# A change to a kernel

A Trainium2 kernel in raw Bass for eight cores. Each change is traced through the code before it is run; then its result is given, and at the end why.

## The inputs

From the reference program:

~~~python
kernel_name = 'mk_adj_preln_d2_adj_r2_b9fc50'
~~~

The reference program's inputs, by name, type and shape, before any split over the cores:

~~~text
x: float32 [8, 1024, 128]
adj: float32 [8, 1024, 1024]
L0_gnn_fc_w: float32 [128, 1024]
L0_gnn_fc_b: float32 [1024]
L0_gnn_q_w: float32 [128, 1]
L0_gnn_q_b: float32 [1]
L0_gnn_k_w: float32 [128, 1]
L0_gnn_k_b: float32 [1]
L0_gnn_fp_w: float32 [1024, 128]
L0_gnn_fp_b: float32 [128]
L1_gnn_w_se: float32 [3, 128]
L1_gnn_b_se: float32 [3]
L1_gnn_conv1_w: float32 [128, 128, 1]
L1_gnn_bn1_g: float32 [128]
L1_gnn_bn1_b: float32 [128]
L1_gnn_bn1_m: float32 [128]
L1_gnn_bn1_v: float32 [128]
L1_gnn_conv2_w: float32 [128, 128, 17]
L1_gnn_bn2_g: float32 [128]
L1_gnn_bn2_b: float32 [128]
L1_gnn_bn2_m: float32 [128]
L1_gnn_bn2_v: float32 [128]
L1_gnn_w_msg: float32 [128, 128]
L1_gnn_b_msg: float32 [128]
L1_gnn_w_ih: float32 [384, 256]
L1_gnn_b_ih: float32 [384]
L1_gnn_w_hh: float32 [384, 128]
L1_gnn_b_hh: float32 [384]
~~~

## The kernel

This version passes the check below. Parts that the changes do not touch are left out, as marked.

~~~python
import math
from contextlib import ExitStack
import numpy as np
import concourse.bass as bass
from concourse import mybir
F32 = mybir.dt.float32
F32R = mybir.dt.float32r
ALU = mybir.AluOpType
ACT = mybir.ActivationFunctionType
AX = mybir.AxisListType
CORES = 8
P = 128
N, D, H, S = 1024, 128, 8, 3
T = N // P
HALF = N // 2
QUARTER = N // 4
# ... lines 17 to 22 stand in the diff
HALF_SPAN = (1.0 - SLOPE) / 2
WARM_UP = (18, 4)
RING = 16
R_ROWS = 2
PARTS = ((0, 5), (5, T))
FIRST_PARTS = ((0, T // 2), (T // 2, T))
JOBS = [(0, *part) for part in FIRST_PARTS] + [(h, 0, T) for h in range(1, H - 2)] + [(h, *part) for part in PARTS for h in (H - 2, H - 1)]
JOB_OF_HEAD = [[job[0] for job in JOBS].index(h) for h in range(H)]
JOBS_DONE = (len(JOBS) - 2, len(JOBS))
ROWS_PROD, ROWS_SQ_N, ROWS_SQ_M = (0, 4), (32, 2), (64, 2)
FEATURES = 96
SIDE_ROWS = 4 * S + 4
# ... lines 35 to 40 stand in the diff
for _name, _cols in (("kq_w", 2), ("ident", P), ("fcb", H), ("qk_b", 2), ("bn", 8), ("b_gate", 6), ("b_dist", 2),
                     ("dist_scale", 2), ("minus_lo", 2), ("fp_b", D), ("b_msg", D)):
    VEC[_name] = (_at, _at + _cols)
# ... lines 44 to 51 left out
RAW_COLS = TAPS * D + 6 * D
def build(nc, x, adj_t_in, fc_t_in, fp_in, vecs_in, late_in, raw_in, out, r_dram):
    with ExitStack() as ctx:
        def sb(name, shape, dt=F32):
            return ctx.enter_context(nc.sbuf_tensor(name, shape, dt))
        def sem(name):
            return ctx.enter_context(nc.semaphore(name))
        with nc.sbuf_tensor("ring", [P, RING, N], F32) as ring, nc.sbuf_tensor("adj_t", [P, T, N], F32) as adj_t, \
# ... lines 60 to 72 stand in the diff
        h1_hi, h1_lo = sb("h1_hi", [P, T * W], F32R), sb("h1_lo", [P, T * W], F32R)
        with nc.sbuf_tensor("values2", [P, T, W], F32) as values2, nc.sbuf_tensor("values3", [P, T, W], F32) as values3:
            pass
        dist_l, dist_r = sb("dist_l", [P, T * W], F32R)[:, 0:N], sb("dist_r", [P, T * W], F32R)[:, 0:N]
        values += [values2, values3]
        with nc.sbuf_tensor("r_row0", [P, N], F32) as r_row0:
            pass
        feat = sb("feat", [P, 4 * SIDE, T], F32R)
        r_row = [r_row0, sb("r_row1", [P, N])]
        w_msg_dist, b_msg_dist = sb("w_msg_dist", [P, MSG_COLS]), sb("b_msg_dist", [P, MSG_COLS])
# ... lines 83 to 104 left out
        ones = sb("ones", [P, P])
        minus_half = sb("minus_half", [P, T])
        bn_aff = sb("bn_aff", [P, 2, 2])
        bn_tmp = sb("bn_tmp", [P, 2, 2])
        b_gate = sb("b_gate", [P, 3])
        with nc.sbuf_tensor("fc_t", [P, H, D], F32) as fc_t, nc.sbuf_tensor("fp", [P, H, D], F32) as fp:
            pass
        conv2_hi = sb("conv2_hi", [P, TAPS, D], F32R)
        conv2_lo = sb("conv2_lo", [P, TAPS, D], F32R)
        w_hh_hi = sb("w_hh_hi", [P, 3 * D], F32R)
# ... lines 115 to 125 stand in the diff
        h1 = layer1[:, 1, :].rearrange("p (t d) -> p t d", t=T)
        h1_t = layer1[:, 2, :]
        raw = layer1[:, :, :].rearrange("p k n -> p (k n)")[:, 0:RAW_COLS]
        taps_raw, ih_raw = raw[:, 0:TAPS * D], raw[:, TAPS * D:RAW_COLS]
# ... lines 130 to 142 stand in the diff
        ln = []
        for i in range(2):
# ... lines 145 to 158 left out
        banks = ctx.enter_context(nc.psum_tensor("banks", [P, 8, HALF], F32))
        def bank_pair(i):
            return banks[:, i:i + 2, :].rearrange("p c n -> p (c n)")
        o_ps = [banks[:, 0:3, :], banks[:, 3:6, :]]
        slot_b = bank_pair(6)
        q0_ps = bank_pair(1)
        w_kq_ps, bias_ps = banks[:, 5, :].rearrange("p (h c) -> p h c", h=H), banks[:, 4, 0:H]
        w_first_ps = banks[:, 0, 0:2 * D]
        kt_ps, km_ps = banks[0:H, 0, 2 * P:3 * P], banks[:, 0, 3 * P:3 * P + H]
        kqv_ps = banks[:, 3:6, 0:3 * (KQ + D)].rearrange("p b (k c) -> p b k c", k=3)
# ... lines 169 to 180 stand in the diff
                         (slice(HALF + QUARTER, N), banks[:, 1, 0:QUARTER])]
        def first_values(t):
# ... lines 183 to 198 left out
        split_hi_ready, split_ready, pads_ready = sem("split_hi_ready"), sem("split_ready"), sem("pads_ready")
# ... lines 200 to 211 left out
        z_ready, values_ready = sem("z_ready"), sem("values_ready")
        h0_hi_ready, h0_split = sem("h0_hi_ready"), sem("h0_split")
        w_val_hi_ready, w_val_split = sem("w_val_hi_ready"), sem("w_val_split")
        tile_filled, tile_used = sem("tile_filled"), sem("tile_used")
        rden_ready, head_added, y_ready = sem("rden_ready"), sem("head_added"), sem("y_ready")
        x_half_ready, y_tanh_ready, x1_ready = sem("x_half_ready"), sem("y_tanh_ready"), sem("x1_ready")
        h1_turned, h1_t_ready = sem("h1_turned"), sem("h1_t_ready")
        h1_biased_ready = sem("h1_biased_ready")
        x1_turned, x1_t_ready = sem("x1_turned"), sem("x1_t_ready")
# ... lines 221 to 224 left out
        feat_turned, dist_ready = sem("feat_turned"), sem("dist_ready")
        conv1_product, conv_raw_ready = sem("conv1_product"), sem("conv_raw_ready")
        conv_filled, conv_hi_ready, conv_lo_ready = sem("conv_filled"), sem("conv_hi_ready"), sem("conv_lo_ready")
        msg_product, msg_added, msg_ready = sem("msg_product"), sem("msg_added"), sem("msg_ready")
        dist_product, kern_ready, masked_ready = sem("dist_product"), sem("kern_ready"), sem("masked_ready")
# ... lines 230 to 235 stand in the diff
        w_hh_hi_ready, w_hh_split = sem("w_hh_hi_ready"), sem("w_hh_split")
        gate_h_product, gate_r_product = sem("gate_h_product"), sem("gate_r_product")
# ... lines 238 to 243 left out
        def block(buf, t):
            return buf[:, t * P:(t + 1) * P]
        def half(buf, i):
            return buf[:, i * HALF:(i + 1) * HALF]
        def tile_slot(j, t):
            return (T * j + t) % RING
        def token_columns(part):
            return slice(PARTS[part][0] * P, PARTS[part][1] * P)
        def pieces(part):
            a, b = PARTS[part][0] * P, PARTS[part][1] * P
# ... lines 254 to 261 stand in the diff
            return T * 2 * (h // 2) + T * (t // (T // 2)) + 2 * (t % (T // 2)) + h % 2 + 1
        blk = ctx.enter_context(nc.Block())
        def load_x(eng, part):
            span = slice(*LN_PARTS[0][part])
            eng.dma_start(x_in[:, span, :], x[:, span, :]).then_inc(x_loaded[part], 16)
        @blk.sync
        def _(sp):
# ... lines 269 to 284 left out
            for i, (cols, _) in enumerate(gate_z_pieces):
                sp.wait_ge(out_ready, i + 1)
                sp.dma_start(out[:, cols], out_t[:, cols]).then_inc(out_stored[i], 16)
# ... lines 288 to 290 left out
        def _(pool):
            pool.memset(ones[:, :], 1.0).then_inc(consts_ready, 1)
            pool.memset(minus_half[:, :], -0.5).then_inc(consts_ready, 1)
            def rstd(layer, part):
                s, span = ln[layer], slice(*LN_PARTS[layer][part])
                pool.wait_ge(s["s_mv"], part + 1)
                pool.tensor_scalar(s["var"][:, span], s["mv"][:, span, 1], EPS, None, ALU.add).then_inc(s["s_var"], 1)
# ... lines 298 to 304 left out
            pool.tensor_scalar(wq_rep[:, :], ones[:, :], w_kq[:, H:H + 1], None, ALU.mult).then_inc(wq_rep_ready, 1)
            pool.wait_ge(vecs_loaded[0], 16)
# ... lines 307 to 315 stand in the diff
            pool.tensor_scalar(feat[:, :, :], ones[:, 0:T][:, None, :].to_broadcast([P, 4 * SIDE, T]), 0.0, None, ALU.mult)\
                .then_inc(feat_clear, 1)
            pool.wait_ge(feat_clear, 1)
# ... lines 319 to 324 stand in the diff
            pool.wait_ge(h1_hi_ready, 1)
            pool.tensor_tensor(h1_lo[:, 0:N], h1_t[:, :], h1_hi[:, 0:N].bitcast(F32), ALU.subtract).then_inc(h1_split, 1)
        @blk.tensor
        def _(pe):
            pe.wait_ge(consts_ready, 1)
            for i in range(sum(WARM_UP)):
                if i == WARM_UP[0]:
                    pe.wait_ge(ln[0]["s_mv"], 2)
                pe.matmul(block(slot_b, 0), ones[:, :], ones[:, :], start=True, stop=True)
# ... lines 334 to 347 left out
            def other_value_weights():
                pe.wait_ge(values_ready, 2 * T)
# ... lines 350 to 361 left out
            def pair_values(k):
# ... lines 363 to 365 left out
                cols = slice(k // 2 * 2 * D, (k // 2 + 1) * 2 * D)
# ... lines 367 to 373 left out
            def spread_q0(i):
                cols = slice(i * N // 4, (i + 1) * N // 4)
# ... lines 376 to 415 left out
            def turn_h1(part):
                pe.wait_ge(ln[1]["s_out"], part + 1)
                if part == 0:
                    pe.wait_ge(values_ready, T * H)
                a, b = PARTS[part]
                for t in range(a, b):
                    last = pe.transpose(block(h1_turn_ps[part], t - a), h1[:, t, :], ident)
                last.then_inc(h1_turned, 1)
            def attend(j, side):
                h, first, end = JOBS[j]
                if j >= 2:
                    pe.wait_ge(head_added, j - 1)
                for t in range(T):
# ... lines 429 to 436 left out
                    last.then_inc(tile_used, 1)
# ... lines 438 to 453 left out
            def messages(part):
                pe.wait_ge(h1_t_ready, part + 1)
                for a, b, g in MSG_GROUPS[part]:
                    for t in range(a, b):
                        last = pe.matmul(msg_banks[g][:, t - a, :], block(h1_t, t), w_msg_dist[:, :], start=True, stop=True)
                    last.then_inc(msg_product, 1)
            def first_conv(part):
                if part == 1:
                    pe.wait_ge(conv_hi_ready, 1)
                project(conv1_ps, conv1_w, part, P, conv1_product)
            def turn_features(part):
                pe.wait_ge(feat_clear, 2)
                pe.wait_ge(feat_ready, part + 1)
                a, b = PARTS[part]
                for t in range(a, b):
# ... lines 469 to 491 stand in the diff
            def distances(m):
                if m == 0:
                    pe.wait_ge(dist_ready, 4)
                elif m == 1:
                    pe.wait_ge(conv_hi_ready, 2)
                else:
                    pe.wait_ge(kern_ready, m - 1)
                for i in range(2):
                    rows = slice(i * SIDE, i * SIDE + SIDE_ROWS)
                    last = pe.matmul(half(dist_ps[m % 2], i), block(dist_l, m)[rows, :], half(dist_r, i)[rows, :],
                                     start=True, stop=True)
                last.then_inc(dist_product, 1)
# ... lines 504 to 515 stand in the diff
            def from_in(g, i):
                hi, lo = ((x_conv_hi, x_conv_lo), (nmp_hi, nmp_lo))[i]
                w_hi, w_lo = w_ih_hi[:, i, g * D:(g + 1) * D], w_ih_lo[:, i, g * D:(g + 1) * D]
                return [(w_hi, hi), (w_hi, lo), (w_lo, hi)]
            def gate(slots, early, late_terms, done, by_halves=False):
                for first, group in ((True, early), (False, late_terms)):
                    if not first and group:
                        pe.wait_ge(nmp_ready, 2)
                    for i in range(2):
                        for n, (w, v) in enumerate(group):
                            ends = n == len(group) - 1 and (not first or not late_terms)
                            last = pe.matmul(slots[i], w, half(v, i), start=(first and n == 0), stop=ends,
                                             skip_group_check=True)
# ... lines 529 to 533 left out
            def halves(slot):
                return [half(slot, 0), half(slot, 1)]
            pe.wait_ge(late_loaded, 16)
            pe.wait_ge(w_msg_dist_ready, 1)
            pe.wait_ge(h1_t_ready, 1)
            pe.wait_ge(head_added, JOBS_DONE[0])
            first_conv(0)
            messages(0)
            pe.wait_ge(conv_filled, 1)
# ... lines 543 to 557 stand in the diff
            gate(halves(gate_h_ps), hidden(2), [], gate_h_product)
# ... lines 559 to 564 stand in the diff
                terms = hidden(1) + from_in(1, 0) + from_in(1, 1)
                for n, (w, v) in enumerate(terms):
                    last = pe.matmul(slot, w, v[:, cols], start=(n == 0), stop=(n == len(terms) - 1))
                last.then_inc(gate_z_product, 1)
        @blk.scalar
        def _(act):
            def copy(dst, src):
                return act.activation(dst, src, ACT.Copy)
            load_x(act, 1)
            for part, (a, b) in enumerate(LN_PARTS[0]):
                act.wait_ge(ln_shift_ready, part + 1)
                for t in range((a + b) // 2, b):
                    last = act.activation(h0[:, t, :], x_in[:, t, :], ACT.Identity, bias=ln_shift[:, t:t + 1],
                                          scale=ln[0]["rstd"][:, t:t + 1])
                last.then_inc(h0_act_ready, 1)
            act.wait_ge(kq_product, 1)
            copy(w_kq.rearrange("p (i h) -> p h i", i=2), w_kq_ps[:, :, 0:2]).then_inc(w_kq_ready, 1)
            act.wait_ge(h0_turned, 1)
            act.activation(half(h0_t, 0), half(slot_b, 0), ACT.Relu).then_inc(h0_t_ready[0], 1)
            act.wait_ge(w_product, 1)
            copy(w_val[:, 0:2, :].rearrange("p h d -> p (h d)"), w_first_ps).then_inc(w_val_ready, 1)
            act.wait_ge(q0_ready, 1)
            act.activation(half(r_row[0], 0), half(r_row[0], 0), ACT.Exp, scale=-HALF_SPAN).then_inc(r0_half_ready, 1)
            act.wait_ge(k_low_ready, 1)
            act.activation(p_col[:, :, :], k_low[:, :, :], ACT.Exp, scale=HALF_SPAN).then_inc(p_half_ready, 1)
            act.wait_ge(p_half_ready, 1)
            act.activation(p_col[:, :, :], p_col[:, :, :], ACT.Square, scale=HALF_C)
            act.activation(v_col[:, :, :], k_low[:, :, :], ACT.Exp, scale=SLOPE).then_inc(pv_ready, 1)
            act.wait_ge(pv_ready, 1)
            def scale_values(h):
                for t in range(T):
# ... lines 596 to 599 left out
                    act.activation(values[h][:, t, 0:D], first_values(t) if h == 0 else block(slot_b, t), ACT.Copy,
                                   scale=v_col[:, t, h:h + 1]).then_inc(values_ready, 1)
# ... lines 602 to 612 left out
            def query_rows():
# ... lines 614 to 616 left out
                act.activation(r_col[:, :, :], r_col[:, :, :], ACT.Square, scale=HALF_C).then_inc(r_col_ready, 1)
            def store_query_rows():
                act.wait_ge(r_turned, 1)
                copy(r_turned_sb[:, :], rt_ps).then_inc(r_turned_read, 1)
# ... lines 621 to 624 left out
            act.activation(half(r_row[0], 1), half(r_row[0], 1), ACT.Exp, scale=-HALF_SPAN).then_inc(r0_half_ready, 1)
# ... lines 626 to 628 left out
            copy(h0_hi, h0_t[:, :]).then_inc(h0_hi_ready, 1)
            for k in range(-1, H - 2):
                if k >= 0:
                    scale_pair(k)
                else:
                    act.wait_ge(ln[0]["s_out"], 2)
                    act.wait_ge(h0_act_ready, 2)
                    act.activation(y[:, :, :], h0[:, :, :], ACT.Relu).then_inc(y_ready, 1)
                    act.wait_ge(w_product, 2)
                    copy(w_val_hi, w_rest_ps).then_inc(w_val_hi_ready, 1)
                if k == 2:
                    act.wait_ge(bout_product, 1)
                    copy(b_msg_dist[:, D:MSG_COLS], b_coord_ps).then_inc(b_msg_dist_ready, 1)
                    copy(b_out[:, :], bout_ps).then_inc(b_out_ready, 1)
                    act.wait_ge(raw_loaded, 16)
                    copy(conv2_hi[:, :, :].rearrange("p k o -> p (k o)"), taps_raw).then_inc(split_hi_ready, 1)
                elif k == 3:
                    copy(w_ih_hi[:, :, :].rearrange("p i n -> p (i n)"), ih_raw).then_inc(split_hi_ready, 1)
                    act.wait_ge(late_loaded, 16)
                    copy(w_hh_hi[:, :], w_hh).then_inc(w_hh_hi_ready, 1)
            def tanh_y(part):
                act.wait_ge(head_added, JOBS_DONE[part])
                span = slice(*PARTS[part])
                act.activation(y_tanh[:, span, :], y[:, span, :], ACT.Tanh, scale=0.5).then_inc(y_tanh_ready, 1)
# ... lines 653 to 685 stand in the diff
                act.wait_ge(masked_ready, m + 1)
                copy(kern_hi[m], kern[m]).then_inc(kern_hi_ready, 1)
# ... lines 688 to 707 stand in the diff
                act.wait_ge(gate_r_product, i + 1)
                act.activation(half(r_gate, i), half(gate_r_ps, i), ACT.Tanh, bias=b_gate[:, 0:1], scale=0.5)\
                   .then_inc(r_ready, 1)
            for i in range(2):
                act.wait_ge(n_added, i + 1)
                act.activation(half(r_gate, i), half(r_gate, i), ACT.Tanh, bias=b_gate_in[:, 0, 2:3])\
                   .then_inc(n_ready, 1)
            for i, (cols, slot) in enumerate(gate_z_pieces):
                act.wait_ge(gate_z_product, i + 1)
                act.activation(z_gate[:, cols], slot, ACT.Tanh, bias=b_gate[:, 1:2], scale=0.5).then_inc(z_tanh_ready, 1)
        @blk.vector
        def _(dve):
# ... lines 720 to 803 left out
            def score_tiles(j):
                h, first, end = JOBS[j]
                cols = slice(first * P, end * P)
# ... lines 807 to 812 left out
                for t in range(T):
                    if j == 0 and t % 2 == 0:
                        dve.wait_ge(adj_loaded[t // 2], 16)
                    if T * j + t >= RING:
                        dve.wait_ge(tile_used, T * j + t + 1 - RING)
                    dve.scalar_tensor_tensor(out=ring[:, tile_slot(j, t), cols], in0=r_row[h % R_ROWS][:, cols],
                                             scalar=p_col[:, t, h:h + 1], in1=adj_t[:, t, cols], op0=ALU.max,
                                             op1=ALU.mult).then_inc(tile_filled, 1)
# ... lines 821 to 824 left out
            def add_head(j):
                h, first, end = JOBS[j]
                blocks = end - first
                dve.wait_ge(tile_used, T * (j + 1))
# ... lines 829 to 840 left out
                for i in range(blocks):
                    last = dve.scalar_tensor_tensor(out=y[:, first + i, :], in0=o_block(j, i)[:, 0:D],
                                                    scalar=rden[:, i:i + 1], in1=y[:, first + i, :], op0=ALU.mult,
# ... lines 844 to 857 stand in the diff
                dve.tensor_copy(b_gate[:, 2:3], b_gate_in[:, 1, 2:3]).then_inc(bn_step, 1)
                dve.wait_ge(bn_step, 5)
                dve.tensor_scalar(b_gate[:, :], b_gate[:, :], 0.5, None, ALU.mult).then_inc(bias_ready, 1)
                dve.tensor_scalar(b_dist_diag[:, :], ident[0:S, 0:S], b_dist[0:S, 1:2], None, ALU.mult).then_inc(b_diag_ready, 1)
                dve.wait_ge(vecs_loaded[1], 16)
                dve.tensor_copy(b_msg_dist[:, 0:D], vec("b_msg")).then_inc(b_msg_dist_ready, 1)
            def split_lo(n, lo, whole, hi):
                dve.wait_ge(split_hi_ready, n + 1)
                dve.tensor_tensor(lo, whole, hi.bitcast(F32), ALU.subtract).then_inc(split_ready, 1)
            def first_output(part):
                span = slice(*PARTS[part])
                dve.wait_ge(y_tanh_ready, part + 1)
                dve.scalar_tensor_tensor(out=x1[:, span, :], in0=y_tanh[:, span, :], scalar=0.5,
                                         in1=x_in[:, span, :], op0=ALU.mult, op1=ALU.add).then_inc(x1_ready, 1)
# ... lines 872 to 882 stand in the diff
                    dve.wait_ge(msg_product, g + 1)
                    dve.tensor_tensor(msg_dist[:, a:b, :], msg_banks[g][:, 0:b - a, :],
                                      b_msg_dist[:, None, :].to_broadcast([P, b - a, MSG_COLS]), ALU.add).then_inc(msg_added, 1)
            def features(part):
# ... lines 887 to 889 left out
                twice = s[:, None, :, :].to_broadcast([P, 2, S, n])
                dve.wait_ge(msg_added, 2 + part)
                dve.tensor_tensor(squares[:, :, a:b], s, s, ALU.mult).then_inc(squares_ready, 1)
# ... lines 893 to 911 left out
                dve.tensor_tensor(q_lo, sums, q_hi.bitcast(F32), ALU.subtract).then_inc(feat_lo_ready, 1)
                dve.wait_ge(feat_lo_ready, part + 1)
                dve.tensor_copy(feat_copies[:, :, 1, :, a:b], feat_copies[:, :, 0, :, a:b]).then_inc(feat_ready, 1)
            def rectify_messages():
                dve.wait_ge(msg_added, 3)
                dve.tensor_scalar(msg, msg, 0.0, None, ALU.max).then_inc(msg_ready, 1)
            def mask_kernel(m):
                dve.wait_ge(kern_ready, m + 1)
                dve.tensor_tensor(kern[m], kern[m], adj_t[:, m, :], ALU.mult).then_inc(masked_ready, 1)
            def split_messages():
                dve.wait_ge(msg_hi_ready, 1)
                dve.wait_ge(x1_ready, 2)
                dve.tensor_tensor(msg_lo[:, :, :], msg, msg_hi[:, :, :].bitcast(F32), ALU.subtract).then_inc(msg_split, 1)
            def split_kernel_lo(m):
# ... lines 926 to 935 stand in the diff
                                         in1=half(x_conv_hi, i).bitcast(F32), op0=ALU.max,
                                         op1=ALU.subtract).then_inc(x_conv_ready, 1)
# ... lines 938 to 943 left out
            dve.tensor_tensor(h0_lo, h0_t[:, :], h0_hi.bitcast(F32), ALU.subtract).then_inc(h0_split, 1)
            add_head(0)
            dve.wait_ge(w_val_hi_ready, 1)
            dve.tensor_tensor(w_val_lo, w_rest_ps, w_val_hi.bitcast(F32), ALU.subtract).then_inc(w_val_split, 1)
            for j in range(len(JOBS)):
# ... lines 949 to 960 left out
                elif j == JOB_OF_HEAD[2]:
                    dve.tensor_scalar(x_in[:, :, :], x_in[:, :, :], 0.5, None, ALU.add).then_inc(x_half_ready, 1)
                elif j == JOB_OF_HEAD[3]:
                    split_lo(0, conv2_lo[:, :, :].rearrange("p k o -> p (k o)"), taps_raw,
                             conv2_hi[:, :, :].rearrange("p k o -> p (k o)"))
                elif j == JOB_OF_HEAD[4]:
                    add_output_bias()
# ... lines 968 to 1003 stand in the diff
            dve.wait_ge(gh_ready, 1)
            for i in range(2):
                dve.wait_ge(r_ready, i + 1)
                dve.scalar_tensor_tensor(out=half(gh_half, i), in0=half(r_gate, i), scalar=1.0, in1=half(gh_half, i),
                                         op0=ALU.add, op1=ALU.mult).then_inc(rgh_ready, 1)
            for i in range(2):
                dve.wait_ge(gate_n_product, i + 1)
                dve.wait_ge(rgh_ready, i + 1)
                dve.tensor_tensor(half(r_gate, i), gate_n_ps[i], half(gh_half, i), ALU.add).then_inc(n_added, 1)
            for i in range(2):
                dve.wait_ge(n_ready, i + 1)
                dve.tensor_tensor(half(step, i), half(h1_t, i), half(r_gate, i), ALU.subtract).then_inc(step_ready, 1)
            dve.wait_ge(kept_ready, 1)
            for i, (cols, _) in enumerate(gate_z_pieces):
                dve.wait_ge(z_tanh_ready, i + 1)
                dve.wait_ge(step_ready, 1 if i == 0 else 2)
                dve.scalar_tensor_tensor(out=out_t[:, cols], in0=z_gate[:, cols], scalar=1.0, in1=step[:, cols],
                                         op0=ALU.subtract, op1=ALU.mult).then_inc(step_scaled, 1)
                dve.wait_ge(step_scaled, i + 1)
                dve.scalar_tensor_tensor(out=out_t[:, cols], in0=out_t[:, cols], scalar=0.5, in1=kept[:, cols],
                                         op0=ALU.mult, op1=ALU.add).then_inc(out_ready, 1)
def _side_by_side(columns, widths):
    joined = np.zeros((P, sum(widths)), np.float32)
    at = 0
# ... lines 1028 to 1031 left out
def kernel(**inputs):
# ... lines 1033 to 1044 left out
    for side, groups in enumerate(((ROWS_PROD, ROWS_SQ_M), (ROWS_PROD, ROWS_SQ_N))):
# ... lines 1046 to 1054 left out
    for side, groups in enumerate((((S, 3 * S), (64 + S, 64 + 2 * S)), ((2 * S, 4 * S), (32 + S, 32 + 2 * S)))):
# ... lines 1056 to 1072 left out
    taps = l1("conv2_w").transpose(1, 2, 0).reshape(P, TAPS * D)
# ... lines 1074 to 1090 left out
~~~

## The check

Each version is built for the chip and then run in the instruction-level simulator with its race detector on. The run must end, and the outputs must be finite and agree with the reference within bounds. A version can fail by a data race, a semaphore race, a deadlock, NaN or inf, wrong values, a read of memory that it has not written, or a refusal by the build. The simulator fills memory that was never written with NaN and refuses most reads of bytes that still belong to an earlier tile. The race detector takes semaphore waits and drains, with what follows from them, as order. Queue order serves between TensorE's matmuls and transposes, except in the row-tile case below; on another engine it does not order a compute instruction's write after an earlier compute instruction's read, whatever the distance. It also counts as data races, when nothing orders them, two engines on one PSUM bank and 32-partition quadrant, reads included; two matmuls from different row tiles of one tiling mode into one bank and quadrant; and two Pool instructions in which different Q7 cores both read or both write the same 16 partitions, the cores being counted from each operand's start partition. A wait on an engine's compute instruction covers its earlier compute instructions. Most reads of SBUF or PSUM bytes last written under another tensor's name are refused, padding included.

## Change 1, to the kernel above

~~~diff
--- before.py
+++ after.py
@@ -17,6 +17,10 @@
 W = D + 1
 TAPS = 17
 PAD = TAPS // 2
+EVEN_TAPS, ODD_TAPS = TAPS // 2 + 1, TAPS // 2
+PLANE = (N + 2 * PAD) // 2
+EDGE = PAD // 2
+WIDE = N // 4 + 2
 EPS = 1e-5
 SLOPE = 0.01
 HALF_C = math.exp(30.0)
@@ -35,6 +39,8 @@
 Q_HI, Q_LO = 4 * S + 2, 4 * S + 3
 SIDE = 32
 MSG_COLS = D + S
+FULL_TILES = (5, 6, 7)
+SPLIT_TILES = T - len(FULL_TILES)
 MSG_GROUPS = (((0, 3, 0), (3, 5, 1)), ((5, 8, 2),))
 VEC = {}
 _at = 0
@@ -60,13 +66,17 @@
                 nc.sbuf_tensor("x_in", [P, T, D], F32) as x_in, nc.sbuf_tensor("h0", [P, T, D], F32) as h0:
             pass
         kern_lo_tiles = sb("kern_lo_tiles", [P, T, N], F32R)
-        sb("ring_rest", [P, RING - T, N])
+        tap_sum_lo = sb("tap_sum_lo", [P, ODD_TAPS, D], F32R)
+        sb("ring_rest", [P, RING - T - 2, N])
+        tap_sum_hi = sb("tap_sum_hi", [P, ODD_TAPS, D], F32R)
         kern_hi_tiles = sb("kern_hi_tiles", [P, T, N], F32R)
         msg_lo = sb("msg_lo", [P, T, D], F32R)
         msg_hi = sb("msg_hi", [P, T, D], F32R)
         h0_t = sb("h0_t", [P, N])
         x_conv_hi = sb("x_conv_hi", [P, N], F32R)
-        y = sb("y", [P, T, D])
+        with nc.sbuf_tensor("y", [P, T, D], F32) as y:
+            pass
+        pair_hi, pair_lo = sb("pair_hi", [P, PLANE], F32R), sb("pair_lo", [P, PLANE], F32R)
         with nc.sbuf_tensor("values0", [P, T, W], F32) as values0, nc.sbuf_tensor("values1", [P, T, W], F32) as values1:
             pass
         values = [values0, values1]
@@ -115,11 +125,12 @@
         w_hh_lo = sb("w_hh_lo", [P, 3 * D], F32R)
         w_ih_hi = sb("w_ih_hi", [P, 2, 3 * D], F32R)
         w_ih_lo = sb("w_ih_lo", [P, 2, 3 * D], F32R)
-        conv_hi = sb("conv_hi", [P, N + 2 * PAD], F32R)
-        conv_lo = sb("conv_lo", [P, N + 2 * PAD], F32R)
+        conv_hi = sb("conv_hi", [P, 2, PLANE], F32R)
+        conv_lo = sb("conv_lo", [P, 2, PLANE], F32R)
+        bn_minus = sb("bn_minus", [P, 1])
         nmp_hi, nmp_lo = dist_l, dist_r
         x_conv_lo = sb("x_conv_lo", [P, N], F32R)
-        h0_hi, h0_lo = conv_hi[:, PAD:PAD + N], conv_lo[:, PAD:PAD + N]
+        h0_hi, h0_lo = (buf.rearrange("p e i -> p (e i)")[:, 0:N] for buf in (conv_hi, conv_lo))
         w_val_hi, w_val_lo = x_conv_hi[:, 0:(H - 2) * D], x_conv_lo[:, 0:(H - 2) * D]
         layer1 = sb("layer1", [P, 3, N])
         x1 = layer1[:, 0, :].rearrange("p (t d) -> p t d", t=T)
@@ -130,13 +141,18 @@
         kern = [ring[:, m, :] for m in range(T)]
         msg_dist = ring[:, 12:14, :].rearrange("p k n -> p (k n)")[:, 0:T * MSG_COLS].rearrange("p (t c) -> p t c", t=T)
         msg, coords = msg_dist[:, :, 0:D], msg_dist[:, :, D:MSG_COLS].rearrange("p t c -> p c t")
-        squares, sq = ring[:, 8, 0:S * T].rearrange("p (c t) -> p c t", c=S), ring[:, 8, S * T:(S + 1) * T]
+        sums_at = ring[:, 13, N - (S + 1) * T:N]
+        squares, sq = sums_at[:, 0:S * T].rearrange("p (c t) -> p c t", c=S), sums_at[:, S * T:(S + 1) * T]
+        tap_sum = h0_t.rearrange("p (k o) -> p k o", o=D)
+        taps = taps_raw.rearrange("p (k o) -> p k o", o=D)
         feat_l, feat_r = feat[:, 0:SIDE_ROWS, :], feat[:, 2 * SIDE:2 * SIDE + SIDE_ROWS, :]
         feat_copies = feat.rearrange("p (s k r) t -> p s k r t", s=2, k=2)[:, :, :, 0:SIDE_ROWS, :]
         kern_hi = [kern_hi_tiles[:, m, :] for m in range(T)]
         kern_lo = [kern_lo_tiles[:, m, :] for m in range(T)]
-        conv_raw, h1_biased, x1_t = ring[:, 9, :], ring[:, 10, :], ring[:, 11, :]
-        x_conv = ring[:, 14, :]
+        conv_raw = ring[:, 9, :].rearrange("p (e i) -> p e i", e=2)
+        h1_biased, x1_t = ring[:, 10, :].rearrange("p (f e i) -> p f e i", f=2, e=2), ring[:, 11, :]
+        x_conv, pair_raw = ring[:, 14, :], ring[:, 14, HALF:N]
+        conv_part = ring[:, 13, QUARTER:QUARTER + HALF].rearrange("p (e i) -> p e i", e=2)
         r_gate, gh_half, z_gate = ring[:, 12, :], ring[:, 13, :], ring[:, 15, :]
         step, kept = ring[:, 0, :], ring[:, 1, :]
         out_t = ring[:, 2, :]
@@ -169,12 +185,13 @@
         rt_ps = banks[0:H * T, 5, 3 * P:4 * P]
         w_rest_ps, bout_ps = slot_b[:, 0:(H - 2) * D], slot_b[:, (H - 2) * D:(H - 1) * D]
         b_coord_ps = slot_b[:, (H - 1) * D:(H - 1) * D + S]
-        h1_turn_ps = [banks[:, 6:8, :].rearrange("p c n -> p (c n)")[:, 0:5 * P], banks[:, 0, 0:3 * P]]
-        conv1_ps, turned_ps = bank_pair(4), [bank_pair(1), banks[:, 6, :]]
-        msg_banks = [banks[:, b, 0:3 * MSG_COLS].rearrange("p (k c) -> p k c", k=3) for b in (6, 7, 0)]
-        conv2_ps = [banks[:, 3, :], banks[:, 0, :]]
+        h1_turn_ps = [banks[:, 6:8, :].rearrange("p c n -> p (c n)")[:, 0:5 * P], banks[:, 2, 0:3 * P]]
+        conv1_ps, turned_ps = bank_pair(4), [bank_pair(6), banks[:, 1, :]]
+        msg_banks = [banks[:, b, 0:3 * MSG_COLS].rearrange("p (k c) -> p k c", k=3) for b in (6, 7, 2)]
+        sums_ps = [banks[:, b, :].rearrange("p (e i) -> p e i", e=2) for b in (3, 6)]
+        odd_ps = [banks[:, b, 0:WIDE] for b in (0, 7)]
         dist_ps = [bank_pair(1), bank_pair(4)]
-        x1_turn_ps, nmp_ps = bank_pair(6), bank_pair(6)
+        x1_turn_ps, nmp_ps = bank_pair(6), [banks[:, 3, :], banks[:, 0, :]]
         gate_h_ps, gate_r_ps = bank_pair(1), bank_pair(4)
         gate_n_ps = [banks[:, 0, :], banks[:, 3, :]]
         gate_z_pieces = [(slice(0, HALF), banks[:, 6, :]), (slice(HALF, HALF + QUARTER), banks[:, 7, 0:QUARTER]),
@@ -230,6 +247,9 @@
         msg_hi_ready, msg_split = sem("msg_hi_ready"), sem("msg_split")
         kern_hi_ready, kern_split = sem("kern_hi_ready"), sem("kern_split")
         nmp_product, nmp_hi_ready, nmp_ready = sem("nmp_product"), sem("nmp_hi_ready"), sem("nmp_ready")
+        tap_sum_ready, tap_sum_hi_ready, tap_sum_split = sem("tap_sum_ready"), sem("tap_sum_hi_ready"), sem("tap_sum_split")
+        pair_ready, pair_hi_ready, pair_split = sem("pair_ready"), sem("pair_hi_ready"), sem("pair_split")
+        conv_mixed = sem("conv_mixed")
         conv2_product, conv2_added = sem("conv2_product"), sem("conv2_added")
         x_conv_hi_ready, x_conv_ready = sem("x_conv_hi_ready"), sem("x_conv_ready")
         h1_hi_ready, h1_split = sem("h1_hi_ready"), sem("h1_split")
@@ -254,8 +274,7 @@
             cuts = [a] + [c for c in (HALF,) if a < c < b] + [b]
             return [slice(c, d) for c, d in zip(cuts, cuts[1:])]
         LN_PARTS = (((0, 4), (4, T)), PARTS)
-        LATE_TAPS = 8
-        DIST_TAPS = (0, 2, 5, 7, 10, 12, 15)
+        DIST_STEPS = (12, 15, 30, 41, 53, 72)
         def values_done(h, t):
             if h < 2:
                 return T * h + t + 1
@@ -307,9 +326,17 @@
             pool.tensor_scalar(bn_tmp[:, :, 0], bn[:, :, 3], EPS, None, ALU.add).then_inc(bn_step, 1)
             pool.wait_ge(bn_step, 1)
             pool.tensor_tensor(bn_tmp[:, :, 1], bn_tmp[:, :, 0], minus_half[:, 0:2], ALU.pow).then_inc(bn_step, 1)
+            def clear(part):
+                return pool.tensor_scalar(part, ones[:, 0:2 * EDGE].rearrange("p (e i) -> p e i", e=2) if len(part.shape) == 3
+                                          else ones[:, 0:EDGE], 0.0, None, ALU.mult)
             pool.wait_ge(late_loaded, 16)
             pool.tensor_copy(w_msg_dist[:, 0:D], w_msg)
             pool.tensor_copy(w_msg_dist[:, D:MSG_COLS], w_dist[:, 0:S]).then_inc(w_msg_dist_ready, 1)
+            pool.wait_ge(values_ready, T * H)
+            for buf in (conv_hi, conv_lo):
+                clear(buf[:, :, 0:EDGE])
+                last = clear(buf[:, :, PLANE - EDGE:PLANE])
+            last.then_inc(pads_ready, 1)
             rstd(1, 0)
             pool.wait_ge(tile_filled, T * JOBS_DONE[0])
             pool.wait_ge(tile_filled, T * len(JOBS))
@@ -319,6 +346,11 @@
             pool.tensor_scalar(feat_l[:, Q_HI - 2:Q_HI, :], ones[:, 0:T][:, None, :].to_broadcast([P, 2, T]), -0.5, None, ALU.mult)
             pool.tensor_scalar(feat_r[:, Q_HI:Q_LO + 1, :], ones[:, 0:T][:, None, :].to_broadcast([P, 2, T]), -0.5, None, ALU.mult)\
                 .then_inc(feat_clear, 1)
+            pool.wait_ge(y_tanh_ready, 2)
+            for buf in (pair_hi, pair_lo):
+                clear(buf[:, 0:EDGE])
+                last = clear(buf[:, PLANE - EDGE:PLANE])
+            last.then_inc(pads_ready, 1)
             rstd(1, 1)
             pool.wait_ge(h1_t_ready, 2)
             pool.tensor_copy(h1_hi[:, 0:N], h1_t[:, :]).then_inc(h1_hi_ready, 1)
@@ -469,23 +501,44 @@
                     last = pe.transpose(block(turned_ps[part], t - a), feat.bitcast(F32)[:, :, t], ident)
                 last.then_inc(feat_turned, 1)
             def convolve(i, side):
-                for k in range(TAPS):
-                    for work in side.get(k, ()):
+                at, odd_at = i * QUARTER, (-1, QUARTER - 2)[i]
+                even, mixed, odd = sums_ps[i][:, 0, :], sums_ps[i][:, 1, :], odd_ps[i]
+                def product(n, ps, w, v, first=False):
+                    for work in side.get(n, ()):
                         work()
-                    at = slice(i * HALF + k, i * HALF + k + HALF)
-                    for n, (w, v) in enumerate(((conv2_hi, conv_hi), (conv2_lo, conv_hi), (conv2_hi, conv_lo))):
-                        if n == 2 and i == 0 and k < LATE_TAPS:
-                            continue
-                        last = pe.matmul(conv2_ps[i], w[:, k, :], v[:, at], start=(k == 0 and n == 0),
-                                         stop=(k == TAPS - 1 and n == 2))
-                    if i == 0 and k == LATE_TAPS - 1:
-                        pe.wait_ge(conv_lo_ready, 1)
-                        for k_late in range(LATE_TAPS):
-                            pe.matmul(conv2_ps[i], conv2_hi[:, k_late, :], conv_lo[:, k_late:k_late + HALF],
-                                      start=False, stop=False, skip_group_check=True)
+                    return pe.matmul(ps, w, v, start=first, stop=False, skip_group_check=True)
+                n = 0
+                for j in range(EVEN_TAPS):
+                    for w in (conv2_hi, conv2_lo):
+                        product(n, even, w[:, 2 * j, :], conv_hi[:, 0, at + j:at + j + QUARTER], n == 0)
+                        n += 1
+                for j in range(1, ODD_TAPS + 1):
+                    for w in (conv2_hi, conv2_lo):
+                        product(n, odd, w[:, 2 * j - 1, :], conv_hi[:, 1, odd_at + j:odd_at + j + WIDE], n == 2 * EVEN_TAPS)
+                        n += 1
+                pe.wait_ge(conv_lo_ready, i + 1)
+                for j in range(EVEN_TAPS):
+                    product(n, even, conv2_hi[:, 2 * j, :], conv_lo[:, 0, at + j:at + j + QUARTER])
+                    n += 1
+                for j in range(1, ODD_TAPS + 1):
+                    product(n, odd, conv2_hi[:, 2 * j - 1, :], conv_lo[:, 1, odd_at + j:odd_at + j + WIDE])
+                    n += 1
+                pe.wait_ge(pads_ready, 2)
+                pe.wait_ge(tap_sum_split, 1)
+                pe.wait_ge(pair_hi_ready, i + 1)
+                for j in range(EVEN_TAPS):
+                    for hi in (True, False):
+                        w = (conv2_hi if hi else conv2_lo)[:, 0, :] if j == 0 else (tap_sum_hi if hi else tap_sum_lo)[:, j - 1, :]
+                        product(n, mixed, w, pair_hi[:, at + j:at + j + QUARTER])
+                        n += 1
+                pe.wait_ge(pair_split, i + 1)
+                for j in range(EVEN_TAPS):
+                    w = conv2_hi[:, 0, :] if j == 0 else tap_sum_hi[:, j - 1, :]
+                    last = product(n, mixed, w, pair_lo[:, at + j:at + j + QUARTER])
+                    n += 1
                 last.then_inc(conv2_product, 1)
             def turn_x1():
-                pe.wait_ge(dist_ready, 4)
+                pe.wait_ge(conv2_added, 2)
                 for t in range(T):
                     last = pe.transpose(block(x1_turn_ps, t), x1[:, t, :], ident)
                 last.then_inc(x1_turned, 1)
@@ -504,12 +557,16 @@
             def pass_messages(m):
                 if m == 0:
                     pe.wait_ge(msg_split, 1)
-                    pe.wait_ge(x1_t_ready, 1)
-                pe.wait_ge(kern_split, m + 1)
-                terms = ((msg_hi, kern_hi), (msg_lo, kern_hi), (msg_hi, kern_lo))
+                    pe.wait_ge(conv2_added, 1)
+                if m in FULL_TILES:
+                    pe.wait_ge(masked_ready, m + 1)
+                    terms = ((msg, kern),)
+                else:
+                    pe.wait_ge(kern_split, m + 1)
+                    terms = ((msg_hi, kern_hi), (msg_lo, kern_hi), (msg_hi, kern_lo))
                 for i in range(2):
                     for n, (sent, tiles) in enumerate(terms):
-                        last = pe.matmul(half(nmp_ps, i), sent[:, m, :], half(tiles[m], i), start=(m == 0 and n == 0),
+                        last = pe.matmul(nmp_ps[i], sent[:, m, :], half(tiles[m], i), start=(m == 0 and n == 0),
                                          stop=(m == T - 1 and n == len(terms) - 1), skip_group_check=True)
                 if m == T - 1:
                     last.then_inc(nmp_product, 1)
@@ -543,15 +600,17 @@
             pe.wait_ge(split_ready, 2)
             pe.wait_ge(pads_ready, 1)
             pe.wait_ge(head_added, JOBS_DONE[1])
-            convolve(0, {8: [lambda: turn_h1(1)], 10: [lambda: messages(1)], 11: [lambda: turn_features(0), lambda: first_conv(1)],
-                         14: [lambda: turn_features(1)]})
-            turn_x1()
-            pe.wait_ge(conv_lo_ready, 2)
-            convolve(1, {k: [lambda m=m: distances(m)] for m, k in enumerate(DIST_TAPS)})
+            convolve(0, {46: [lambda: turn_h1(1)], 58: [lambda: messages(1)],
+                         68: [lambda: turn_features(0), lambda: first_conv(1)]})
+            turn_features(1)
+            pe.wait_ge(conv_filled, 2)
+            convolve(1, {n: [lambda m=m: distances(m)] for m, n in enumerate(DIST_STEPS)})
             for m in range(T):
                 pass_messages(m)
-                if m == 0:
-                    distances(T - 1)
+                if m < T - len(DIST_STEPS):
+                    distances(m + len(DIST_STEPS))
+                if m == 4:
+                    turn_x1()
             pe.wait_ge(kern_ready, T)
             pe.wait_ge(w_hh_split, 1)
             pe.wait_ge(h1_split, 1)
@@ -559,6 +618,7 @@
             pe.wait_ge(x_conv_ready, 2)
             gate(halves(gate_r_ps), hidden(0) + from_in(0, 0), from_in(0, 1), gate_r_product, by_halves=True)
             gate(gate_n_ps, from_in(2, 0), from_in(2, 1), gate_n_product, by_halves=True)
+            pe.wait_ge(x1_t_ready, 1)
             for i, (cols, slot) in enumerate(gate_z_pieces):
                 if i == 2:
                     pe.wait_ge(gh_ready, 1)
@@ -653,33 +713,45 @@
             def copy_h1_t(part):
                 act.wait_ge(h1_turned, part + 1)
                 act.activation(h1_t[:, token_columns(part)], h1_turn_ps[part], ACT.Relu).then_inc(h1_t_ready, 1)
+            def conv_input(part, buf, at):
+                cols = token_columns(part)
+                return act.activation(buf[:, :, at + cols.start // 2:at + cols.stop // 2],
+                                      conv1_ps[:, cols].rearrange("p (i e) -> p e i", e=2), ACT.Relu,
+                                      bias=bn_aff[:, 0, 1:2], scale=bn_aff[:, 0, 0:1])
             def conv_input_hi(part):
-                cols = token_columns(part)
                 act.wait_ge(conv1_product, part + 1)
-                act.activation(conv_hi[:, PAD + cols.start:PAD + cols.stop], conv1_ps[:, cols], ACT.Relu,
-                               bias=bn_aff[:, 0, 1:2], scale=bn_aff[:, 0, 0:1]).then_inc(conv_filled, 1)
+                act.wait_ge(pads_ready, 1)
+                conv_input(part, conv_hi, EDGE).then_inc(conv_filled, 1)
             def conv_input_raw(part):
-                cols = token_columns(part)
-                act.activation(conv_raw[:, cols], conv1_ps[:, cols], ACT.Relu, bias=bn_aff[:, 0, 1:2],
-                               scale=bn_aff[:, 0, 0:1]).then_inc(conv_hi_ready, 1)
+                conv_input(part, conv_raw, 0).then_inc(conv_hi_ready, 1)
+            def split_pairs_hi(part):
+                a, b = token_columns(part).start // 2, token_columns(part).stop // 2
+                act.wait_ge(pair_ready, part + 1)
+                copy(pair_hi[:, EDGE + a:EDGE + b], pair_raw[:, a:b]).then_inc(pair_hi_ready, 1)
             def copy_features(part):
                 cols = token_columns(part)
                 act.wait_ge(feat_turned, part + 1)
                 for side, buf in enumerate((dist_l, dist_r)):
                     copy(buf[0:2 * SIDE, cols], turned_ps[part][side * 2 * SIDE:(side + 1) * 2 * SIDE, 0:cols.stop - cols.start]).then_inc(dist_ready, 1)
             tanh_y(0)
+            act.wait_ge(tap_sum_ready, 1)
+            act.wait_ge(tile_used, T * (len(JOBS) - 1))
+            copy(tap_sum_hi[:, :, :], tap_sum).then_inc(tap_sum_hi_ready, 1)
             copy_h1_t(0)
             act.wait_ge(bias_ready, 2)
             conv_input_hi(0)
             tanh_y(1)
             conv_input_raw(0)
+            split_pairs_hi(0)
             copy_h1_t(1)
+            act.wait_ge(h1_t_ready, 2)
+            act.activation(h1_biased[:, :, :, :], h1_t.rearrange("p (f i e) -> p f e i", f=2, e=2), ACT.Identity,
+                           bias=bn_aff[:, 1, 1:2]).then_inc(h1_biased_ready, 1)
             copy_features(0)
             conv_input_hi(1)
             conv_input_raw(1)
             copy_features(1)
-            act.wait_ge(h1_t_ready, 2)
-            act.activation(h1_biased[:, :], h1_t[:, :], ACT.Identity, bias=bn_aff[:, 1, 1:2]).then_inc(h1_biased_ready, 1)
+            split_pairs_hi(1)
             act.wait_ge(msg_ready, 1)
             copy(msg_hi[:, :, :], msg).then_inc(msg_hi_ready, 1)
             def split_kernel_hi(m):
@@ -688,20 +760,19 @@
             def conv_hi_part(i):
                 act.wait_ge(conv2_added, i + 1)
                 act.activation(half(x_conv_hi, i), half(x_conv, i), ACT.Relu).then_inc(x_conv_hi_ready, 1)
-            act.wait_ge(x1_turned, 1)
-            copy(x1_t[:, :], x1_turn_ps).then_inc(x1_t_ready, 1)
             for m in range(T):
                 act.wait_ge(dist_product, m + 1)
                 act.activation(kern[m], dist_ps[m % 2], ACT.Exp, scale=2.0).then_inc(kern_ready, 1)
-                if m > 0:
+                if 0 < m <= SPLIT_TILES:
                     split_kernel_hi(m - 1)
                 if m == 1:
                     conv_hi_part(0)
-            split_kernel_hi(T - 1)
             conv_hi_part(1)
+            act.wait_ge(x1_turned, 1)
+            copy(x1_t[:, :], x1_turn_ps).then_inc(x1_t_ready, 1)
             act.wait_ge(nmp_product, 1)
             for i in range(2):
-                copy(half(nmp_hi, i), half(nmp_ps, i)).then_inc(nmp_hi_ready, 1)
+                copy(half(nmp_hi, i), nmp_ps[i]).then_inc(nmp_hi_ready, 1)
             act.wait_ge(gate_h_product, 1)
             act.activation(gh_half[:, :], gate_h_ps, ACT.Identity, bias=b_gate[:, 2:3], scale=0.5).then_inc(gh_ready, 1)
             for i in range(2):
@@ -844,14 +915,11 @@
                                                     op1=ALU.add)
                 last.then_inc(head_added, 1)
             def late_biases():
-                for buf in (conv_hi, conv_lo):
-                    for at in (0, PAD + N):
-                        last = dve.tensor_scalar(buf[:, at:at + PAD], ones[:, 0:PAD], 0.0, None, ALU.mult)
-                last.then_inc(pads_ready, 1)
                 dve.wait_ge(bn_step, 2)
                 dve.tensor_tensor(bn_aff[:, :, 0], bn[:, :, 0], bn_tmp[:, :, 1], ALU.mult).then_inc(bn_step, 1)
                 dve.wait_ge(bn_step, 3)
                 dve.tensor_tensor(bn_tmp[:, :, 0], bn[:, :, 2], bn_aff[:, :, 0], ALU.mult).then_inc(bn_step, 1)
+                dve.tensor_scalar(bn_minus[:, :], bn_aff[:, 1, 0:1], -1.0, None, ALU.mult)
                 dve.wait_ge(bn_step, 4)
                 dve.tensor_tensor(bn_aff[:, :, 1], bn[:, :, 1], bn_tmp[:, :, 0], ALU.subtract).then_inc(bias_ready, 1)
                 dve.tensor_tensor(b_gate[:, 0:2], b_gate_in[:, 0, 0:2], b_gate_in[:, 1, 0:2], ALU.add)
@@ -872,11 +940,27 @@
                 dve.wait_ge(x1_ready, part + 1)
                 moments(1, x1, part)
             def split_conv_in(part):
-                cols = token_columns(part)
-                padded = slice(PAD + cols.start, PAD + cols.stop)
+                cols = slice(token_columns(part).start // 2, token_columns(part).stop // 2)
+                padded = slice(EDGE + cols.start, EDGE + cols.stop)
                 dve.wait_ge(conv_hi_ready, part + 1)
-                dve.tensor_tensor(conv_lo[:, padded], conv_raw[:, cols], conv_hi[:, padded].bitcast(F32),
+                dve.wait_ge(pads_ready, 1)
+                dve.tensor_tensor(pair_raw[:, cols], conv_raw[:, 0, cols], conv_raw[:, 1, cols], ALU.add)\
+                   .then_inc(pair_ready, 1)
+                dve.tensor_tensor(conv_lo[:, :, padded], conv_raw[:, :, cols], conv_hi[:, :, padded].bitcast(F32),
                                   ALU.subtract).then_inc(conv_lo_ready, 1)
+            def split_pairs_lo(part):
+                cols = slice(token_columns(part).start // 2, token_columns(part).stop // 2)
+                padded = slice(EDGE + cols.start, EDGE + cols.stop)
+                dve.wait_ge(pair_hi_ready, part + 1)
+                dve.tensor_tensor(pair_lo[:, padded], pair_raw[:, cols], pair_hi[:, padded].bitcast(F32), ALU.subtract)\
+                   .then_inc(pair_split, 1)
+            def sum_taps():
+                dve.wait_ge(values_ready, T * H)
+                dve.tensor_tensor(tap_sum, taps[:, 2:TAPS:2, :], taps[:, 1:TAPS:2, :], ALU.add).then_inc(tap_sum_ready, 1)
+            def split_tap_sums():
+                dve.wait_ge(tap_sum_hi_ready, 1)
+                dve.tensor_tensor(tap_sum_lo[:, :, :], tap_sum, tap_sum_hi[:, :, :].bitcast(F32), ALU.subtract)\
+                   .then_inc(tap_sum_split, 1)
             def messages(part):
                 dve.wait_ge(b_msg_dist_ready, 2)
                 for a, b, g in MSG_GROUPS[part]:
@@ -926,10 +1010,24 @@
                 dve.wait_ge(kern_hi_ready, m + 1)
                 dve.tensor_tensor(kern_lo[m], kern[m], kern_hi[m].bitcast(F32), ALU.subtract).then_inc(kern_split, 1)
             def conv_add(i):
+                scale, minus = bn_aff[:, 1, 0:1], bn_minus[:, 0:1]
+                odd = odd_ps[i]
+                x_even, x_odd = (half(x_conv, i).rearrange("p (i e) -> p e i", e=2)[:, e, :] for e in range(2))
+                part = conv_part
                 dve.wait_ge(conv2_product, i + 1)
+                if i == 1:
+                    dve.wait_ge(conv2_added, 1)
                 dve.wait_ge(h1_biased_ready, 1)
-                dve.scalar_tensor_tensor(out=half(x_conv, i), in0=conv2_ps[i], scalar=bn_aff[:, 1, 0:1],
-                                         in1=half(h1_biased, i), op0=ALU.mult, op1=ALU.add).then_inc(conv2_added, 1)
+                dve.scalar_tensor_tensor(out=part, in0=sums_ps[i], scalar=scale, in1=h1_biased[:, i], op0=ALU.mult,
+                                         op1=ALU.add).then_inc(conv_mixed, 1)
+                dve.wait_ge(conv_mixed, 2 * i + 1)
+                dve.scalar_tensor_tensor(out=part[:, 1, :], in0=sums_ps[i][:, 0, :], scalar=minus, in1=part[:, 1, :],
+                                         op0=ALU.mult, op1=ALU.add).then_inc(conv_mixed, 1)
+                dve.scalar_tensor_tensor(out=x_even, in0=odd[:, i:i + QUARTER], scalar=scale, in1=part[:, 0, :],
+                                         op0=ALU.mult, op1=ALU.add)
+                dve.wait_ge(conv_mixed, 2 * i + 2)
+                dve.scalar_tensor_tensor(out=x_odd, in0=odd[:, i + 1:i + 1 + QUARTER], scalar=minus, in1=part[:, 1, :],
+                                         op0=ALU.mult, op1=ALU.add).then_inc(conv2_added, 1)
             def conv_lo_part(i):
                 dve.wait_ge(x_conv_hi_ready, i + 1)
                 dve.scalar_tensor_tensor(out=half(x_conv_lo, i), in0=half(x_conv, i), scalar=0.0,
@@ -968,36 +1066,42 @@
                     split_lo(1, w_ih_lo[:, :, :].rearrange("p i n -> p (i n)"), ih_raw,
                              w_ih_hi[:, :, :].rearrange("p i n -> p (i n)"))
                 elif j == JOB_OF_HEAD[5]:
+                    sum_taps()
                     dve.wait_ge(w_hh_hi_ready, 1)
                     dve.tensor_tensor(w_hh_lo[:, :], w_hh, w_hh_hi[:, :].bitcast(F32), ALU.subtract).then_inc(w_hh_split, 1)
                 elif j == JOBS_DONE[0] - 1:
                     dve.wait_ge(x_half_ready, 1)
                     first_output(0)
                     normalise(1, x1, h1, 0)
+                elif j == JOBS_DONE[0]:
+                    split_tap_sums()
             first_output(1)
             split_conv_in(0)
             messages(0)
             normalise(1, x1, h1, 1)
+            split_pairs_lo(0)
             features(0)
             messages(1)
             features(1)
             split_conv_in(1)
             rectify_messages()
             conv_add(0)
+            split_pairs_lo(1)
+            split_messages()
             mask_kernel(0)
-            split_messages()
+            conv_lo_part(0)
             mask_kernel(1)
             split_kernel_lo(0)
-            conv_lo_part(0)
             for m in range(2, T):
                 mask_kernel(m)
-                split_kernel_lo(m - 1)
-            split_kernel_lo(T - 1)
-            conv_add(1)
-            conv_lo_part(1)
+                if m - 1 < SPLIT_TILES:
+                    split_kernel_lo(m - 1)
+                if m == 4:
+                    conv_add(1)
+                    conv_lo_part(1)
             for i in range(2):
                 dve.wait_ge(nmp_hi_ready, i + 1)
-                dve.tensor_tensor(half(nmp_lo, i), half(nmp_ps, i), half(nmp_hi, i).bitcast(F32), ALU.subtract)\
+                dve.tensor_tensor(half(nmp_lo, i), nmp_ps[i], half(nmp_hi, i).bitcast(F32), ALU.subtract)\
                    .then_inc(nmp_ready, 1)
             dve.wait_ge(x1_t_ready, 1)
             dve.tensor_tensor(kept[:, :], h1_t[:, :], x1_t[:, :], ALU.add).then_inc(kept_ready, 1)
~~~

### Trace

1. Hunks, in order.
- Constants: EVEN_TAPS 9, ODD_TAPS 8, PLANE 520, EDGE 4, WIDE 258; FULL_TILES (5,6,7), SPLIT_TILES 5.
- SBUF: `tap_sum_lo` and `tap_sum_hi` carved from the ring span; `pair_hi`/`pair_lo` over `y`; conv buffers become two planes; `bn_minus`.
- Views: `squares` moves to ring 13, `pair_raw` ring 14, `conv_part` ring 13.
- PSUM: turn, message, conv, nmp banks reassigned.
- Semaphores: tap-sum, pair, `conv_mixed`.
- Pool clears pads, in two steps of `pads_ready`.
- PE: a three-product even/odd convolution, new side steps, unsplit tiles 5..7, later `turn_x1`.
- ACT and DVE: matching reorders.

2. Is the algebra right? With plane index i, let A[i] = sum w[2j] xe[i+j], B[i] = sum w[2j+1] xo[i+j], M[i] = sum g[j](xe+xo)[i+j], g0 = w0, gj = w[2j]+w[2j-1]. Even output is A+B[i]. M expands to A + the odd output + B[i+1], so the odd output is M-A-B[i+1]. `taps[:, 2:TAPS:2]` plus `taps[:, 1:TAPS:2]` gives eight sums, indexed `j - 1`. The odd bank holds B[odd_at+1+c]: i=0 gives B[c], i=1 gives B[255+c]. `odd[:, i:i + QUARTER]` is B[0..] then B[256..]; `i + 1` is one later. `minus` is applied to both A and B. The algebra closes.

3. Bounds: the last odd read ends at 254+8+258 = 520; the last even at 256+8+256 = 520; the first odd starts at -1+1 = 0. Half 0 reads up to index 265, and part 0 fills 4..324, so half 0 needs part 0 only. Pads are 0..4 and 516..520.

4. SBUF layout. The ring's 16N becomes 8N + N + 6N + N, so `tap_sum_lo` is slot 8, `tap_sum_hi` slot 15, and `kern_hi_tiles` still covers `adj_t`. There are 11 jobs; odd jobs use slots 8..15. ACT writes slot 15 after `tile_used` 80, which covers job 9, the last odd one. DVE writes slot 8 after `tap_sum_hi_ready`, which follows that. `squares` has left slot 8. `z_gate` overwrites slot 15 only after gate products queued behind both convolutions.

5. `pair_hi` + `pair_lo` are 4160 bytes over 4096 of `y`. `values0` is allocated after them, so the 64-byte excess is not shared. Pool clears after `y_tanh_ready` 2; DVE and ACT write interiors after `first_output(1)`'s same wait. Pads and interiors are disjoint, and PE waits for `pads_ready` 2. Growth is small.

6. `tap_sum` is `h0_t`. `sum_taps` waits for `values_ready` 64, so the value products and earlier PE work are complete, as are ACT's earlier reads. The sum reads `taps_raw` at j = 6. `x1` overwrites it at j = 8 after `y_tanh_ready`, itself after `head_added` 9, a later DVE increment: ordered. The PE lines feeding the last values are left out; job 7 needs the second half of pair 6/7, so they cannot trail it.

7. `conv_hi` pads overlap `h0_hi`. Pool clears after `values_ready` 64, and `conv_input_hi` waits for `pads_ready` 1. Pool operands are SBUF, 3-D shape [P,2,4] on both sides. Legal.

8. Convolve counts: 18 even, 16 odd, 9+8 low (34..50), 18 mixed (51..68), 9 last (69..77). Starts fall at n = 0 and n = 18, in different banks. Mixed shares even's bank without start: the Trainium skill's PSUM page says the start clears bits over the whole bank, so mixed overwrites its own columns first, then adds. No matmul carries stop. That page says the last-matmul flag has no observable effect; `skip_group_check=True` is passed. How the builder treats an unclosed group is not printed.

9. Deadlock in convolve(0)? n=46 needs normalise part 1, which DVE reaches after `split_conv_in(0)` and `messages(0)`. n=51 needs pair_hi 1, `pads_ready` 2 and the tap split. n=58 needs `copy_h1_t(1)`, issued after `split_pairs_hi(0)`. n=68 needs features(0), behind `split_pairs_lo(0)`. Then features(1) needs message group 2, done at 58. All precede.

10. Deadlock in convolve(1)? Distances at 30, 41, 53, 72 need `kern_ready` 1 to 4. ACT's high splits to tile 2 need masks that DVE issues before `conv_add(1)`. At DVE m=4, `conv_add(1)` needs the end of convolve(1): reachable. `conv_lo_part(1)` needs ACT's `conv_hi_part(1)`, after all eight exponentials. ACT m=5 splits tile 4, masked already; m=6 and 7 split nothing. Distances 6 and 7 follow pass_messages 0 and 1, needing `kern_split` 1 and 2. PE then waits for `kern_split` 5, given at DVE m=5. No cycle.

11. PSUM reuse.
- Banks 6,7: message groups, turned features, half 1. DVE's message reads precede `feat_ready` 1; ACT's feature read precedes `conv_filled` 2.
- Bank 2: `h1_t_ready` 2 separates turn and messages; distances(0) follows `dist_ready` 4, behind DVE's reads.
- Bank 5: first_conv(1) waits for `conv_hi_ready` 1; distances(1) waits for 2.
- Banks 3,0: nmp waits for `conv2_added` 1; gate n follows `nmp_ready` 2 in gate r.
- Banks 6,7 again: `turn_x1` waits for `conv2_added` 2; gate z waits for `x1_t_ready`.

12. Unsplit tiles: `kern[5..7]` stay under the ring name because SPLIT_TILES stops `kern_lo` overwriting them. `masked_ready` 6..8 orders the read. `msg` is F32 in rings 12 and 13; `gh_half` overwrites ring 13 only after `nmp_product`. Both operands are F32.

13. `conv_add` on DVE: `conv_mixed` waits 1,2 then 3,4 cover each RAW; the first write of half 1 waits for `conv2_added` 1, so earlier reads of `conv_part` are done. `conv_part` (256..768 of ring 13), the message tail (to 24) and squares (from 992) are disjoint. `x_conv` half 1 overwrites `pair_raw` after `conv2_product` 2, which PE issues after `pair_split` 2. `bn_minus` reads `bn_aff` after `bn_step` 3 and is consumed far behind the `bias_ready` chain. One PSUM input per instruction.

14. Forecast: nothing fails. The riskiest new access is the write of `tap_sum_hi` over a ring slot, closed by `act.wait_ge(tile_used, T * (len(JOBS) - 1))`. Residual doubt rests on the missing stop flags and the unprinted PE lines.

Verdict before the run: it passes the check (chance of passing: 80 in 100).

### Result

The version passed the check. It also gave the right result on a Trainium2 chip.

## Why change 1 passed

A near version failed with a data race:

~~~text
RaceCondition: Single-core race (core 0)
WRITE(ring) without proper synchronization with prior op WRITE(ring) which is DVE instruction #295, but this WRITE is only synchronized with DVE instructions through #291.
Prior Instruction I-2096 : DVE TensorScalarPtr wait:S[msg_added]>=3 out=[dt.float32@ring_set+12288:[[16384, 128], [131, 8], [1, 128]]] in=[dt.float32@ring_set+12288:[[16384, 128], [131, 8], [1, 128]], 0] op0=AluOpType.max reverse0=False op1=AluOpType.bypass reverse1=False apply_transpose=False is_tensor_scalar_addr=False is_scalar_tensor_tensor=False is_tensor_tensor_scan=False negate_second_output=False  update:S[msg_ready]++1
[cut]
~~~

From that version to this one:

~~~diff
--- before.py
+++ after.py
@@ -153,5 +153,5 @@
         h1_biased, x1_t = ring[:, 10, :].rearrange("p (f e i) -> p f e i", f=2, e=2), ring[:, 11, :]
         x_conv, pair_raw = ring[:, 14, :], ring[:, 14, HALF:N]
-        conv_part = [ring[:, 13, 0:HALF].rearrange("p (e i) -> p e i", e=2), ring[:, 12, 0:HALF].rearrange("p (e i) -> p e i", e=2)]
+        conv_part = ring[:, 13, QUARTER:QUARTER + HALF].rearrange("p (e i) -> p e i", e=2)
         r_gate, gh_half, z_gate = ring[:, 12, :], ring[:, 13, :], ring[:, 15, :]
         step, kept = ring[:, 0, :], ring[:, 1, :]
@@ -1014,6 +1014,8 @@
                 odd = odd_ps[i]
                 x_even, x_odd = (half(x_conv, i).rearrange("p (i e) -> p e i", e=2)[:, e, :] for e in range(2))
-                part = conv_part[i]
+                part = conv_part
                 dve.wait_ge(conv2_product, i + 1)
+                if i == 1:
+                    dve.wait_ge(conv2_added, 1)
                 dve.wait_ge(h1_biased_ready, 1)
                 dve.scalar_tensor_tensor(out=part, in0=sums_ps[i], scalar=scale, in1=h1_biased[:, i], op0=ALU.mult,
~~~

The tightest spot is scratch inside ring slot 13. `msg_dist` holds T * MSG_COLS = 8 × 131 = 1048 floats, so its last 24 lie in slot 13 at 0..24. `squares` and `sq` start at 1024 − 32 = 992. `conv_part = ring[:, 13, QUARTER:QUARTER + HALF]` takes 256..768, clear of both.

The near version took `ring[:, 13, 0:HALF]` for half 0. The message names the earlier write: the DVE max with `update:S[msg_ready]++1`, that is `rectify_messages()`. Its rows are 131 apart, so the last token starts at 917 and its 128 columns reach 1045, 21 of them in slot 13. The lines shown do not name the later write. The differing lines move only `conv_part`, and `conv_add(1)` comes after `split_messages()`, whose wait on `msg_hi_ready` follows `msg_ready`. That leaves `conv_add(0)`'s first write to `part`, which follows directly with no wait on `msg_ready`; its second write starts at column 256. By the check's stated rule, waits and drains give order, not the DVE queue; the message says the write was synchronized only through #291, not #295. In this version the same two instructions are still neighbours, and disjoint columns alone protect them.

One buffer now serves both halves, so `dve.wait_ge(conv2_added, 1)` keeps half 1's first write behind half 0's last read. Even in order, the near version would replace message columns that later products need (not run).

The trace in hindsight. The forecast was right. Step 13 decided it: 256..768, tail to 24 and squares from 992 recount correctly, as does the `conv2_added` wait. Step 3's "reads up to index 265" is false: 265 is the exclusive end (−1 + 8 + 258), so the last index is 264. Step 10's "high splits to tile 2" is true but wider than needed: `kern_ready` 4 comes at ACT m=3, before that trip's split, so only the splits of tiles 0 and 1 precede it. Neither changes the outcome. Step 6's order of the value products rested on left-out lines, and step 8 left unclosed groups open; the run settles for the check that the build takes matmuls without stop. Step 14 names `tap_sum_hi` as riskiest; the near run points to `conv_part`.

To carry over. When a change places scratch in a partly used ring slot, compute where a neighbouring view that spills over from the previous slot ends. Adjacent DVE writes need disjoint columns, or a wait or an explicit drain between them.
